# A change to a kernel

A Trainium2 kernel in Tile. Each change is traced through the code before it is run; then its result is given, and at the end why.

## The inputs

From the reference program:

~~~python
kernel_name = 'mk_macaron_d1_jaxref_r8_2745a8'
_drawn_inputs = setup_inputs
def setup_inputs(seed: int=0):
    np.random.seed(seed)
    _w = jnp.asarray
    def _L0_attn_setup():
        import jax, jax.numpy as jnp
        import numpy as np
        import math
        HIDDEN = 256
        NUM_HEADS = 16
        HEAD_SIZE = HIDDEN // NUM_HEADS
        BATCH = 2
        SEQ = 256
        key = jax.random.key(seed)
        k_x, k_wq, k_bq, k_wo, k_bo = jax.random.split(key, 5)
        scale_in = 1.0 / math.sqrt(HIDDEN)
        return {'x': jax.random.normal(k_x, (BATCH, SEQ, HIDDEN), dtype=jnp.float32), 'Wqkv': jax.random.normal(k_wq, (HIDDEN, 3 * HIDDEN), dtype=jnp.float32) * scale_in, 'bqkv': jax.random.normal(k_bq, (3 * HIDDEN,), dtype=jnp.float32) * 0.01, 'Wo': jax.random.normal(k_wo, (HIDDEN, HIDDEN), dtype=jnp.float32) * scale_in, 'bo': jax.random.normal(k_bo, (HIDDEN,), dtype=jnp.float32) * 0.01}
    _L0_attn_in = _L0_attn_setup()
    def _L0_ffn_setup():
        import jax, jax.numpy as jnp
        import numpy as np
        HIDDEN = 256
        N_EXPERTS = 8
        N_SHARED = 2
        TOP_K = 2
        MOE_FF = 176
        SHARED_FF = N_SHARED * MOE_FF
        SCALE = 2.5
        BATCH, SEQ = (2, 128)
        key = jax.random.key(seed)
        ks = jax.random.split(key, 8)
        s = 0.02
        return {'hidden_states': jax.random.normal(ks[0], (BATCH, SEQ, HIDDEN), jnp.float32), 'gate_w': jax.random.normal(ks[1], (N_EXPERTS, HIDDEN), jnp.float32) * s, 'shared_wg': jax.random.normal(ks[2], (SHARED_FF, HIDDEN), jnp.float32) * s, 'shared_wu': jax.random.normal(ks[3], (SHARED_FF, HIDDEN), jnp.float32) * s, 'shared_wd': jax.random.normal(ks[4], (HIDDEN, SHARED_FF), jnp.float32) * s, 'exp_wg': jax.random.normal(ks[5], (N_EXPERTS, MOE_FF, HIDDEN), jnp.float32) * s, 'exp_wu': jax.random.normal(ks[6], (N_EXPERTS, MOE_FF, HIDDEN), jnp.float32) * s, 'exp_wd': jax.random.normal(ks[7], (N_EXPERTS, HIDDEN, MOE_FF), jnp.float32) * s}
    _L0_ffn_in = _L0_ffn_setup()
    _d = {'L0_attn_x': _L0_attn_in['x'], 'L0_attn_Wqkv': _L0_attn_in['Wqkv'], 'L0_attn_bqkv': _L0_attn_in['bqkv'], 'L0_attn_Wo': _L0_attn_in['Wo'], 'L0_attn_bo': _L0_attn_in['bo'], 'L0_ffn_gate_w': _L0_ffn_in['gate_w'], 'L0_ffn_shared_wg': _L0_ffn_in['shared_wg'], 'L0_ffn_shared_wu': _L0_ffn_in['shared_wu'], 'L0_ffn_shared_wd': _L0_ffn_in['shared_wd'], 'L0_ffn_exp_wg': _L0_ffn_in['exp_wg'], 'L0_ffn_exp_wu': _L0_ffn_in['exp_wu'], 'L0_ffn_exp_wd': _L0_ffn_in['exp_wd']}
    _x0 = _d['L0_attn_x']
    _d['L0_attn_x'] = jax.random.normal(jax.random.fold_in(jax.random.key(seed), 1), (4, 512, 256), dtype=_x0.dtype)
    del _x0
    return _d
def setup_inputs(seed=0):
    import zlib
    import numpy as np
    out = dict(_drawn_inputs(seed))
    spreads = {}
    factors = {'L0_attn_bqkv': 4.878,
     'L0_attn_bo': 5.872,
     'L0_ffn_gate_w': 8.569,
     'L0_ffn_shared_wg': 2.893,
     'L0_ffn_shared_wu': 2.862,
     'L0_ffn_shared_wd': 2.857,
     'L0_ffn_exp_wg': 2.721,
     'L0_ffn_exp_wu': 2.692,
     'L0_ffn_exp_wd': 2.679}
    for name, (base, spread) in spreads.items():
        noise = np.random.default_rng([zlib.crc32(name.encode()), seed]).standard_normal(out[name].shape)
        drawn = base * np.exp(spread * noise) if base else spread * noise
        out[name] = jnp.asarray(drawn.astype(out[name].dtype))
    for name, factor in factors.items():
        out[name] = (out[name] * factor).astype(out[name].dtype)
    return out
~~~

## The kernel

This version passes the check below. Parts that the changes do not touch are left out, as marked.

~~~python
from contextlib import ExitStack
import concourse.bass as bass
import concourse.tile as tile
from concourse import mybir
from concourse.masks import make_causal_mask, make_identity, make_lower_triangular
from concourse._compat import with_exitstack
F32 = mybir.dt.float32
I32 = mybir.dt.int32
U32 = mybir.dt.uint32
PE = mybir.EngineType.PE
SP = mybir.EngineType.SP
AF = mybir.ActivationFunctionType
# ... lines 13 to 15 left out
DRAM = bass.MemoryType.DRAM
P = 128
B = 4
S = 512
D = 256
NT = S // P
KD = D // P
H = 16
HD = 16
NG = 4
NH = 2
E = 8
FE = 176
FS = 352
NC = 3
G2 = 2 * FE
FH = FE // 2
T = B * S
W = D + 16
ROWS = T + P
PADROW = E * ROWS
# ... lines 37 to 45 left out
def macaron(ctx: ExitStack, tc: tile.TileContext, x_in, wqkv_in, bqkv_in, wo_in, bo_in, gate_in,
            swg_in, swu_in, swd_in, egu_in, ewd_in, out):
    nc = tc.nc
    const = ctx.enter_context(tc.tile_pool(name="const", bufs=1))
    work = ctx.enter_context(tc.tile_pool(name="work", bufs=2))
    dram = ctx.enter_context(tc.tile_pool(name="dram", bufs=1, space=DRAM))
    ps = ctx.enter_context(tc.tile_pool(name="ps", bufs=2, space=PSUM))
    def pair_of_banks(name):
        return ps.tile([P, 2, S], F32, tag="pair", name=name)
    def bank(name, tag="single"):
        return ps.tile([P, S], F32, tag=tag, name=name)
    def dense(name):
        return bank(name, "dense")
    xs = [const.tile([P, NT, D], F32, name=f"x{b}") for b in range(B)]
# ... lines 60 to 62 left out
    wsg = const.tile([P, KD, FS], F32, name="wsg")
    wsu = const.tile([P, KD, FS], F32, name="wsu")
# ... lines 65 to 70 left out
    bo = const.tile([P, D], F32, name="bo")
    bqk = const.tile([P, 2, NH], F32, name="bqk")
# ... lines 73 to 75 left out
    nc.scalar.dma_start(out=wsg, in_=swg_in.rearrange("(k p) f -> p k f", p=P))
    nc.sync.dma_start(out=wsu, in_=swu_in.rearrange("(k p) f -> p k f", p=P))
# ... lines 78 to 81 left out
    for lo in (0, E * G2 // 2):
        hi = lo + E * G2 // 2
        nc.sync.dma_start(out=wgu[:, :, lo:hi], in_=egu_in[:, lo:hi].rearrange("(k p) f -> p k f", p=P))
# ... lines 85 to 87 left out
    nc.sync.dma_start(out=bv, in_=bqkv_in[2 * D:3 * D].partition_broadcast(P))
    nc.sync.dma_start(out=bo, in_=bo_in.partition_broadcast(P))
    with nc.allow_non_contiguous_dma(reason="512 biases, once"):
        nc.sync.dma_start(out=bqk, in_=bqkv_in[0:2 * D].rearrange("(s h p) -> p s h", s=2, h=NH))
    ident = const.tile([P, P], F32, name="ident")
    make_identity(nc, ident)
    power = const.tile([P, NT], F32, name="power")
    nc.vector.memset(power, -0.5)
    desc = const.tile([P, NT, E], F32, name="desc")
    for e in range(E):
        nc.vector.memset(desc[:, :, e:e + 1], float(E - e))
    triangle = const.tile([P, S], F32, name="triangle")
    nc.gpsimd.memset(triangle, 0.0)
    make_causal_mask(nc, triangle[:, S - P:S], mask_val=DROP)
    later = const.tile([P, P], F32, name="later")
    make_lower_triangular(nc, later, val=1.0, diag=False)
    ones = const.tile([P, P], F32, name="ones")
    nc.gpsimd.memset(ones, 1.0)
    nfloor = const.tile([P, NT], F32, name="nfloor")
    nc.gpsimd.memset(nfloor, -MASKED)
    nc.gpsimd.affine_select(
        out=nfloor, in_=nfloor, compare_op=ALU.not_equal, fill=BIG,
        base=-(S - 1), pattern=[[P, NT]], channel_multiplier=1,
    )
    def numbers(pool, name, pattern, base=0, channel=0):
        t = pool.tile([P] + [n for _, n in pattern], F32, name=name)
        nc.gpsimd.iota(t, pattern=pattern, base=base, channel_multiplier=channel,
                       allow_small_or_imprecise_dtypes=True)
        return t
    token = numbers(const, "token", [[P, B * NT]], channel=1)
    first_row = numbers(const, "first_row", [[0, NT], [ROWS, E]])
    filled = numbers(const, "filled", [[0, E], [P, T // P]])
    block = numbers(const, "block", [[1, NB], [0, E]])
    block_row = numbers(const, "block_row", [[P, NB]])
    blank = const.tile([P, W], F32, name="blank")
    nc.gpsimd.memset(blank, 0.0)
    nc.gpsimd.iota(blank[:, D:D + 1], pattern=[[0, 1]], base=T, channel_multiplier=1,
                   allow_small_or_imprecise_dtypes=True)
    nc.gpsimd.memset(blank[:, D + 1:D + 2], -1.0)
    ticked = const.tile([1, 1], F32, name="ticked")
    dispatched, returned = {}, {}
# ... lines 129 to 161 stand in the diff
            stats[b] = work.tile([P, NT, 2], F32, tag="mv", name="mv", bufs=4)
        for t in tiles:
            st = work.tile([P, 6], F32, tag="st", name="st", bufs=4)
            nc.vector.bn_stats(st, xs[b][:, t, :])
            nc.vector.bn_aggr(stats[b][:, t, :], st)
    def root(b):
        rs = work.tile([P, NT], F32, tag="rs", name="rs", bufs=4)
        nc.gpsimd.tensor_scalar(rs, stats[b][:, :, 1], EPS, None, ALU.add)
        nc.gpsimd.tensor_tensor(rs, rs, power, ALU.pow)
        roots[b] = rs
    def offset(b):
        shift = work.tile([P, NT], F32, tag="nmr", name="nmr", bufs=4)
        nc.vector.scalar_tensor_tensor(shift, stats[b][:, :, 0], -1.0, roots[b], ALU.mult, ALU.mult)
        shifts[b] = shift
    def scale(b, tiles=range(NT), pool=None):
        if tiles[0] == 0:
            normed[b] = (pool or work).tile([P, NT, W], F32, tag="xn", name="xn", bufs=4 if pool else 2)
        for t in tiles:
            nc.scalar.activation(
                normed[b][:, t, 0:D], xs[b][:, t, :], AF.Identity,
                bias=shifts[b][:, t:t + 1], scale=roots[b][:, t:t + 1],
            )
    def transposed(src, k, dst):
        pt = dense("pt")
# ... lines 186 to 188 left out
    rowsT, counts, gates, tops = {}, {}, {}, {}
    moves = {0: [], 2: []}
    backs = {0: [], 2: []}
    SYNC = mybir.DependencyInfo(mybir.DependencyClass.Sync, mybir.DependencyReason.DATA)
    def apart(group, members, ins):
        tc.declare_no_dep(ins, group=group, reason="distinct rows")
        tc.add_to_no_dep_group(group, ins)
        members.append(ins)
    def tick():
        nc.gpsimd.memset(ticked, 0.0)
    def after(ins, others):
        for o in others:
            tc.add_manual_dep(ins, o.name, SYNC, reason="rows written through indices")
    def small(tag, shape=(P, NT, E)):
        return work.tile(list(shape), F32, tag=tag, name=tag)
    def over(v):
        return v.unsqueeze(2).to_broadcast([P, NT, E])
    def logits(b, half):
        if half == 0:
            tops[b] = {"pl": dense("pl")[:, 0:NT * E].rearrange("p (t e) -> p t e", e=E)}
        pl = tops[b]["pl"]
        for t in (2 * half, 2 * half + 1):
            for k in range(KD):
                nc.tensor.matmul(
                    pl[:, t, :], lhsT=rowsT[b][:, k, t * P:(t + 1) * P], rhs=gw[:, k, :],
                    start=(k == 0), stop=(k == KD - 1),
                )
    def sigmoid(b, i):
        r = tops[b]
        if i == 0:
            r["sc"] = small("r_sc")
            nc.vector.tensor_scalar(r["sc"], r["pl"], -80.0, None, ALU.max)
            nc.scalar.activation(r["sc"], r["sc"], AF.Exp, scale=-1.0)
        else:
            nc.vector.tensor_scalar(r["sc"], r["sc"], 1.0, None, ALU.add)
            nc.vector.reciprocal(r["sc"], r["sc"])
    def top(b, n):
# ... lines 226 to 241 left out
    def count(layer, b):
        r = tops[b]
        r["both"] = small("r_both")
        nc.vector.tensor_tensor(r["both"], r["hot"][:, 0], r["hot"][:, 1], ALU.add)
        if b == 0:
            counts[layer] = const.tile([P, B * NT + 1, E], F32, name=f"counts{layer}")
            nc.vector.memset(counts[layer][:, 0], 0.0)
        cum = counts[layer]
        for t in range(NT):
            n = b * NT + t
            nc.vector.tensor_tensor(cum[:, n + 1], cum[:, n], r["both"][:, t], ALU.add)
    def label(b):
        xn = normed[b]
        nc.gpsimd.memset(xn[:, :, D + 2:W], 0.0)
        nc.gpsimd.tensor_copy(xn[:, :, D], token[:, NT * b:NT * (b + 1)])
        nc.gpsimd.tensor_copy(xn[:, :, D + 1], tops[b][0])
    def rank(layer, b):
        r = tops[b]
        cum = counts[layer][:, b * NT:(b + 1) * NT]
        pp = dense("pp")[:, 0:NT * E]
        both = r["both"]
        nc.tensor.matmul(pp, lhsT=later, rhs=both.rearrange("p t e -> p (t e)"), start=True, stop=False)
        nc.tensor.matmul(pp, lhsT=ones, rhs=cum.rearrange("p t e -> p (t e)"), start=False, stop=True)
        row = small("r_row")
        nc.vector.tensor_tensor(row, pp.rearrange("p (t e) -> p t e", e=E), first_row, ALU.add)
        sel = small("r_sel", (P, 2, NT, E))
        nc.vector.tensor_tensor(sel, r["hot"], row.unsqueeze(1).to_broadcast([P, 2, NT, E]), ALU.mult)
        dest = small("r_dest", (P, 2, NT))
        nc.vector.tensor_reduce(dest, sel, AX.X, ALU.add)
        at = r["at"] = work.tile([P, 2, NT], U32, tag="r_at", name="r_at")
        nc.vector.tensor_copy(at, dest)
    def gate(layer, b):
        best = tops[b]["best"]
        den = small("r_den", (P, NT))
        nc.vector.scalar_tensor_tensor(den, best[:, 0], 1e-20, best[:, 1], ALU.add, ALU.add)
        rec = small("r_rec", (P, NT))
        nc.vector.reciprocal(rec, den)
        g = work.tile([P, 2, NT], F32, tag="gate", name="gate", bufs=B + 1)
        nc.vector.scalar_tensor_tensor(
            g, best, 0.5 * SCALE, rec.unsqueeze(1).to_broadcast([P, 2, NT]), ALU.mult, ALU.mult
        )
        gates[layer, b] = g
    def send(layer, b, i):
        t, n = i // 2, i % 2
        at = tops[b]["at"]
        tick()
        apart(f"moved{layer}", moves[layer], nc.gpsimd.indirect_dma_start(
            out=dispatched[layer][:], out_offset=bass.IndirectOffsetOnAxis(ap=at[:, n, t:t + 1], axis=0),
            in_=normed[b][:, t, :], in_offset=None,
        ).ins)
# ... lines 292 to 296 left out
    def plan(fp, layer):
        def small(name, shape, dt=F32):
            return fp.tile(list(shape), dt, tag=name, name=name)
# ... lines 300 to 314 left out
        end = small("p_end", (P, E))
# ... lines 316 to 336 left out
    def experts(fp, layer, table, fill):
# ... lines 338 to 340 left out
        def load(p):
            xb = fp.tile([P, 2, W], F32, tag="xb", name="xb", bufs=5)
            for i, j in enumerate(pairs[p]):
                r = value(rows_i[0:1, j:j + 1], SP, PADROW)
                ins = nc.sync.dma_start(out=xb[:, i], in_=dispatched[layer][bass.ds(r, P), :]).ins
                after(ins, moves[layer])
            xbs[p] = xb
        def turn_rows(p):
# ... lines 349 to 358 left out
            nc.vector.tensor_tensor(
                second[:, 0:n], xb[:, 0:n, D + 1], number[:, j:j + n], ALU.not_equal
            )
            to = fp.tile([P, 2], U32, tag="to", name="to", bufs=6)
            nc.vector.scalar_tensor_tensor(
                to[:, 0:n], second[:, 0:n], float(T), xb[:, 0:n, D], ALU.mult, ALU.add
            )
            ids[p] = to
        def gate_up(p):
            xT, n = xTs.pop(p), len(pairs[p])
            gu = pair_of_banks("gu")
            for i, j in enumerate(pairs[p]):
                o = value(gu_i[0:1, j:j + 1], PE, (E - 1) * G2)
                for k in range(KD):
                    nc.tensor.matmul(
                        gu[:, i, 0:G2], lhsT=xT[:, i, k], rhs=wgu[:, k, bass.ds(o, G2)],
                        start=(k == 0), stop=(k == KD - 1),
                    )
            a = fp.tile([P, 2, FE], F32, tag="ab", name="ab", bufs=2)
            nc.scalar.activation(a[:, 0:n], gu[:, 0:n, 0:FE], AF.Silu)
            hb = fp.tile([P, 2, FE], F32, tag="hb", name="hb", bufs=2)
            nc.vector.tensor_tensor(hb[:, 0:n], a[:, 0:n], gu[:, 0:n, FE:G2], ALU.mult)
            hbs[p] = hb
        def turn_hidden(p):
            hb, n = hbs.pop(p), len(pairs[p])
            pt = dense("ht")[0:FH].rearrange("p (i c q) -> p i c q", i=2, c=2)
# ... lines 385 to 387 left out
            hT = fp.tile([FH, 2, 2, P], F32, tag="hT", name="hT", bufs=2)
            nc.vector.tensor_copy(hT[:, 0:n], pt[:, 0:n])
            hTs[p] = hT
        def down(p):
            hT, n, to = hTs.pop(p), len(pairs[p]), ids.pop(p)
            py = bank("yb").rearrange("p (i d) -> p i d", d=D)
            for i, j in enumerate(pairs[p]):
                o = value(d_i[0:1, j:j + 1], PE, (E - 1) * D)
                for c in range(2):
                    nc.tensor.matmul(
                        py[:, i], lhsT=hT[:, i, c], rhs=wd[:, c, bass.ds(o, D)],
                        start=(c == 0), stop=(c == 1),
                    )
            y = fp.tile([P, 2, D], F32, tag="yb", name="yb", bufs=3)
            nc.scalar.copy(y[:, 0:n], py[:, 0:n])
            for i in range(n):
                tick()
                apart(f"back{layer}", backs[layer], nc.gpsimd.indirect_dma_start(
                    out=returned[layer][:], out_offset=bass.IndirectOffsetOnAxis(ap=to[:, i:i + 1], axis=0),
                    in_=y[:, i], in_offset=None, bounds_check=2 * T - 1, oob_is_err=False,
                ).ins)
        AHEAD = 3
        N = len(pairs)
        for p in range(AHEAD):
            load(p)
        for s in range(N + 3):
            if s + AHEAD < N:
                load(s + AHEAD)
            for f, p in ((turn_rows, s), (gate_up, s - 1), (turn_hidden, s - 2), (down, s - 3)):
# ... lines 417 to 434 stand in the diff
                xs[b][:, t], fetched[layer, b][:, n, t], gates[layer, b][:, n, t:t + 1], xs[b][:, t],
                ALU.mult, ALU.add,
            )
    def weighted(layer, b, i):
        t, n = i // 2, i % 2
        y = fetched[layer, b][:, n, t]
        nc.scalar.mul(y, y, gates[layer, b][:, n, t:t + 1])
    def joined(layer, b, i):
# ... lines 443 to 476 stand in the diff
                m = rows_of(c)
                nc.tensor.matmul(
# ... lines 479 to 487 stand in the diff
    def attention(ap, beside):
        xnTs, qs, ks, mxs, oTs, prs, os = {}, {}, {}, {}, {}, {}, {}
        wes, sums, ats, aTs, avs = {}, {}, {}, {}, {}
        def turn_in(b, k):
            if k == 0:
                xnTs[b] = work.tile([P, KD, S], F32, tag="xnT", name="xnT")
            transposed(normed[b], k, xnTs[b])
        def project(b, half, s):
            xnT = xnTs[b]
            pq = dense("pq")
            for k in range(KD):
                c0 = s * D + half * P
                nc.tensor.matmul(
                    pq, lhsT=wqkv[:, k, c0:c0 + P], rhs=xnT[:, k, :], start=(k == 0), stop=(k == KD - 1)
                )
            name = ("qT", "kT")[s]
            to = ap.tile([P, 2, S], F32, tag=name, name=name, bufs=3)
            for v in range(2):
                if s == 0:
                    nc.vector.tensor_scalar(
                        to[:, v], pq, qscale[:, v:v + 1], qbias[:, v, half:half + 1], ALU.mult, ALU.add
                    )
                else:
                    nc.scalar.activation(
                        to[:, v], pq, AF.Identity, bias=kbias[:, v, half:half + 1], scale=own[:, v:v + 1]
                    )
            (qs, ks)[s][b, half] = to
        def values(b, i):
            xnT = xnTs[b]
            pv = dense("pv").rearrange("p (n d) -> p n d", d=D)
            for n in range(2):
                t = 2 * i + n
                for k in range(KD):
                    nc.tensor.matmul(
                        pv[:, n], lhsT=xnT[:, k, t * P:(t + 1) * P],
                        rhs=wqkv[:, k, 2 * D:3 * D], start=(k == 0), stop=(k == KD - 1),
                    )
            for n in range(2):
                nc.vector.tensor_tensor(
                    va[:, 2 * i + n, :, 1:1 + HD], pv[:, n].rearrange("p (h d) -> p h d", d=HD),
                    bv.rearrange("p (h d) -> p h d", d=HD), ALU.add,
                )
        def behind(b):
            bh = ap.tile([P, 2, H, 1 + HD], F32, tag="behind", name="behind")
            live = va[:, :, :, 0:1 + HD]
            nc.gpsimd.tensor_tensor(bh[:, 1], live[:, 2], live[:, 3], ALU.add)
            nc.gpsimd.tensor_tensor(bh[:, 0], live[:, 1], bh[:, 1], ALU.add)
            sums[b] = [bh[:, 0], bh[:, 1], live[:, 3]]
        def bias(b, q):
            xv = xs[b][:, 2 * q:2 * q + 2]
            nc.gpsimd.tensor_tensor(xv, xv, bo.unsqueeze(1).to_broadcast([P, 2, D]), ALU.add)
        def rows(r):
            return slice(32 * r, 32 * r + 32)
        def max_pair(w, pair):
            b, g, t = w // 16, w // 4 % 4, TILES[w % 4]
            half, v, n = g // 2, g % 2, (t + 1) * P
            if w % 16 == 0 and pair == 0:
                mxs[b] = ap.tile([P, NT, H], F32, tag="mx", name="mx", bufs=2)
# ... lines 546 to 571 left out
        def exp_pair(w, pair):
            b, g, c = w // 16, w // 4 % 4, w % 4
            half, v, n = g // 2, g % 2, S - c * P
# ... lines 575 to 589 left out
        def weigh(j, part):
            b, g = j // 4, j % 4
            if part == 0:
                avs[j] = dense("av")
            av = avs[j]
            for c in (2 * part, 2 * part + 1):
                pr = prs.pop(4 * j + c)
                for r in range(4):
                    nc.tensor.matmul(
                        av[rows(r), c * P:S], lhsT=va[:, c, 4 * g + r, :], rhs=pr[:, r],
                        start=(c == 0), stop=(c == NT - 1),
                    )
            if part == 1:
                if g == 0:
                    oTs[b] = ap.tile([P, NG, S], F32, tag="oT", name="oT")
                nc.scalar.copy(oTs[b][:, g, :], av)
        def masked_weight(b):
            we = ap.tile([P, NT, H], F32, tag="we", name="we", bufs=1)
            nc.vector.scalar_tensor_tensor(
                we, mxs[b], -1.0, nfloor.unsqueeze(2).to_broadcast([P, NT, H]), ALU.mult, ALU.min
            )
            nc.vector.tensor_scalar(we, we, -MASKED, MASKED, ALU.min, ALU.add)
            nc.scalar.activation(we, we, AF.Exp)
            wes[b] = we
            os[b] = ap.tile([P, NT, H, 1 + HD], F32, tag="o", name="o")
        def masked(b, t):
            pw = dense("pw")[:, 0:H * (1 + HD)].rearrange("p (h d) -> p h d", d=1 + HD)
            nc.tensor.matmul(pw, lhsT=later, rhs=va[:, t, :, 0:1 + HD], start=True, stop=(t == NT - 1))
            if t < NT - 1:
                nc.tensor.matmul(pw, lhsT=ones, rhs=sums[b][t], start=False, stop=True)
            nc.vector.tensor_tensor(
                os[b][:, t], pw, wes[b][:, t].unsqueeze(2).to_broadcast([P, H, 1 + HD]), ALU.mult
            )
        def normalize(b, t):
            if t == 0:
                ats[b] = ap.tile([P, NT, D], F32, tag="at", name="at")
            pa = dense("pa")
            for g in range(NG):
                nc.tensor.transpose(pa[:, g * P:(g + 1) * P], oTs[b][:, g, t * P:(t + 1) * P], ident)
            o = os[b][:, t]
            nc.vector.tensor_tensor(o, o, pa.rearrange("p (h d) -> p h d", d=32)[:, :, 0:1 + HD], ALU.add)
            rc = ap.tile([P, H], F32, tag="rc", name="rc", bufs=2)
            nc.vector.reciprocal(rc, o[:, :, 0])
            nc.vector.tensor_tensor(
                ats[b][:, t].rearrange("p (h d) -> p h d", d=HD), o[:, :, 1:1 + HD],
                rc.unsqueeze(2).to_broadcast([P, H, HD]), ALU.mult,
            )
        def turn(b, k):
            if k == 0:
                aTs[b] = work.tile([P, KD, S], F32, tag="fT", name="aT")
            transposed(ats[b], k, aTs[b])
        def output(b, i):
            aT = aTs[b]
            py = dense("py").rearrange("p (j d) -> p j d", d=D)
            for n in range(2):
                t = 2 * i + n
                for k in range(KD):
                    nc.tensor.matmul(
                        py[:, n], lhsT=aT[:, k, t * P:(t + 1) * P], rhs=wo[:, k, :],
                        start=(k == 0), stop=(k == KD - 1),
                    )
            xv = xs[b][:, 2 * i:2 * i + 2]
            nc.vector.tensor_tensor(xv, xv, py, ALU.add)
        def at_round(s, f, *args):
            beside.setdefault(s, []).append((f, args))
# ... lines 655 to 815 stand in the diff
    import concourse.bacc as bacc
    from concourse.bass_utils import run_bass_kernel_spmd
    a = {k.split("_", 1)[1]: np.asarray(v) for k, v in inputs.items()}
    heads = np.arange(D).reshape(NH, 4, 2, HD).transpose(0, 2, 1, 3).reshape(D)
    cols = np.concatenate([np.arange(2 * D), 2 * D + heads])
    given = {
        "x": a["attn_x"],
        "wqkv": a["attn_Wqkv"][:, cols],
        "bqkv": a["attn_bqkv"][cols],
        "wo": a["attn_Wo"][heads],
        "bo": a["attn_bo"],
        "gate": a["ffn_gate_w"].T,
        "swg": a["ffn_shared_wg"].T,
        "swu": a["ffn_shared_wu"].T,
        "swd": a["ffn_shared_wd"].T,
        "egu": np.concatenate([a["ffn_exp_wg"], a["ffn_exp_wu"]], axis=1).reshape(E * G2, D).T,
        "ewd": a["ffn_exp_wd"].transpose(2, 0, 1).reshape(FE, E * D),
    }
    nc = bacc.Bacc("TRN2", target_bir_lowering=False, num_devices=1)
    arrays, args = {}, []
    for name, v in given.items():
        v = np.ascontiguousarray(v)
        arrays[f"in_{name}"] = v
        args.append(nc.dram_tensor(f"in_{name}", v.shape, mybir.dt.from_np(v.dtype), kind="ExternalInput").ap())
    args.append(nc.dram_tensor("out", (B, S, D), F32, kind="ExternalOutput").ap())
    with tile.TileContext(nc) as tc:
        macaron(tc, *args)
    r = run_bass_kernel_spmd(nc, [arrays], core_ids=[0])
    return r.results[0]["out"]
~~~

## The check

Each version is built for the chip and then run in the instruction-level simulator with its race detector on. The run must end, and the outputs must be finite and agree with the reference within bounds. A version can fail by a data race, a semaphore race, a deadlock, NaN or inf, wrong values, a read of memory that it has not written, or a refusal by the build. The simulator fills memory that was never written with NaN and refuses most reads of bytes that still belong to an earlier tile. Tile gives a tile its slot at its first write; tiles of one tag take their slots in the order in which the code first writes them, while other ready work may be reordered; a deadlock over slots is found when the kernel is built.

## Change 1, to the kernel above

~~~diff
--- before.py
+++ after.py
@@ -129,33 +129,31 @@
     for layer in (0, 2):
         dispatched[layer] = dram.tile([PADROW + P, W], F32, name=f"dispatched{layer}")
         returned[layer] = dram.tile([2 * T, D], F32, name=f"returned{layer}")
-        nc.gpsimd.dma_start(out=dispatched[layer][PADROW:PADROW + P, :], in_=blank)
+        nc.scalar.dma_start(out=dispatched[layer][PADROW:PADROW + P, :], in_=blank)
+    va = const.tile([P, NT, H, 32], F32, name="va")
+    spread = [const.tile([P, NT, 4, 32], F32, name=f"spread{v}") for v in range(2)]
+    own = const.tile([P, 2], F32, name="own")
+    extra = const.tile([P, 2], F32, name="extra")
+    qscale = const.tile([P, 2], F32, name="qscale")
+    qbias = const.tile([P, 2, NH], F32, name="qbias")
+    kbias = const.tile([P, 2, NH], F32, name="kbias")
+    def blanks():
+        nc.gpsimd.memset(va, 0.0)
+        nc.gpsimd.memset(va[:, :, :, 0:1], 1.0)
+        for v in range(2):
+            nc.gpsimd.memset(spread[v], 0.0)
     def constants():
-        own = const.tile([P, 2], F32, name="own")
-        extra = const.tile([P, 2], F32, name="extra")
         blocks = ident.rearrange("p (r c) -> p r c", c=32)
         for v in range(2):
             nc.vector.tensor_reduce(own[:, v:v + 1], blocks[:, :, 16 * v:16 * v + 16], AX.XY, ALU.add)
             at0 = 16 * (1 - v)
             nc.vector.tensor_reduce(extra[:, v:v + 1], blocks[:, :, at0:at0 + 1], AX.XY, ALU.add)
-        qscale = const.tile([P, 2], F32, name="qscale")
         nc.vector.tensor_scalar(qscale, extra, -0.25, 0.25, ALU.mult, ALU.add)
-        qbias = const.tile([P, 2, NH], F32, name="qbias")
-        kbias = const.tile([P, 2, NH], F32, name="kbias")
         for v in range(2):
             nc.vector.tensor_scalar(qbias[:, v], bqk[:, 0], qscale[:, v:v + 1], None, ALU.mult)
             nc.vector.tensor_scalar(
                 kbias[:, v], bqk[:, 1], own[:, v:v + 1], extra[:, v:v + 1], ALU.mult, ALU.add
             )
-        va = const.tile([P, NT, H, 32], F32, name="va")
-        nc.gpsimd.memset(va, 0.0)
-        nc.gpsimd.memset(va[:, :, :, 0:1], 1.0)
-        spread = []
-        for v in range(2):
-            t = const.tile([P, NT, 4, 32], F32, name=f"spread{v}")
-            nc.gpsimd.memset(t, 0.0)
-            spread.append(t)
-        return own, extra, qscale, qbias, kbias, va, spread
     stats, roots, shifts, normed = {}, {}, {}, {}
     def measure(b, tiles=range(NT)):
         if tiles[0] == 0:
@@ -417,18 +415,20 @@
                 if 0 <= p < N:
                     f(p)
             if s >= N:
-                fill.pop(0)()
+                fill()
     fetched = {}
     def fetch(layer, b, pool=None):
         ys = fetched[layer, b] = (pool or work).tile(
-            [P, 2, NT, D], F32, tag="ys", name="ys", bufs=3 if pool else 1
+            [P, 2, NT, D], F32, tag="ys", name="ys", bufs=B if pool else 1
         )
-        for n in range(2):
-            lo = n * T + b * S
-            ins = nc.sync.dma_start(
-                out=ys[:, n], in_=returned[layer][lo:lo + S, :].rearrange("(t p) d -> p t d", p=P)
-            ).ins
-            after(ins, backs[layer])
+        for q in range(NT // 2):
+            for n in range(2):
+                lo = n * T + b * S + 2 * q * P
+                ins = nc.sync.dma_start(
+                    out=ys[:, n, 2 * q:2 * q + 2],
+                    in_=returned[layer][lo:lo + 2 * P, :].rearrange("(t p) d -> p t d", p=P),
+                ).ins
+                after(ins, backs[layer])
     def merge(layer, b, t):
         for n in range(2):
             nc.vector.scalar_tensor_tensor(
@@ -443,34 +443,40 @@
         t, n = i // 2, i % 2
         nc.gpsimd.tensor_tensor(xs[b][:, t], xs[b][:, t], fetched[layer, b][:, n, t], ALU.add)
     def store(b, q):
-        nc.sync.dma_start(
+        nc.scalar.dma_start(
             out=out[b, 2 * q * P:(2 * q + 2) * P, :].rearrange("(n p) d -> p n d", p=P),
             in_=xs[b][:, 2 * q:2 * q + 2],
         )
-    hs = {}
-    def shared(b, i):
+    hs, pending, waiting = {}, [], []
+    PIECES = 2 * NC + 2
+    def shared(b, i, wide):
         xnT = rowsT[b]
         if i < 2 * NC:
-            c, i = i // 2, i % 2
+            c, up = i // 2, i % 2
             m = rows_of(c)
-            gs = dense("gs")
-            w = (wsg, wsu)[i]
+            if not wide:
+                gs = dense("gs")
+            elif up:
+                gs = hs[b, c, "pair"][:, 1]
+            else:
+                hs[b, c, "pair"] = pair_of_banks("gs")
+                gs = hs[b, c, "pair"][:, 0]
+            w = (wsg, wsu)[up]
             for k in range(KD):
                 nc.tensor.matmul(
                     gs[:m], lhsT=w[:, k, c * P:c * P + m], rhs=xnT[:, k, :],
                     start=(k == 0), stop=(k == KD - 1),
                 )
-            if i == 0:
-                h = work.tile([P, S], F32, tag="h", name="h", bufs=NC + 1)
+            def gated():
+                h = hs[b, c] = work.tile([P, S], F32, tag="h", name="h", bufs=NC + 1)
                 nc.scalar.activation(h[:m], gs[:m], AF.Tanh, scale=0.5)
                 nc.vector.scalar_tensor_tensor(h[:m], h[:m], 1.0, gs[:m], ALU.add, ALU.mult)
-                hs[b, c] = h
-            else:
+            def times():
                 h = hs[b, c]
                 nc.vector.tensor_tensor(h[:m], h[:m], gs[:m], ALU.mult)
-            return
+            return times if up else gated
         q = i - 2 * NC
-        po = dense("po").rearrange("p (i d) -> p i d", d=D)
+        po = (bank("po") if wide else dense("po")).rearrange("p (i d) -> p i d", d=D)
         for i in range(2):
             t = 2 * q + i
             for c in range(NC):
@@ -479,9 +485,20 @@
                     po[:, i, :], lhsT=hs[b, c][:m, t * P:(t + 1) * P], rhs=wsd[:m, c, :],
                     start=(c == 0), stop=(c == NC - 1),
                 )
-        xv = xs[b][:, 2 * q:2 * q + 2, :]
-        nc.vector.scalar_tensor_tensor(xv, po, 0.25, xv, ALU.mult, ALU.add)
-    PIECES = 2 * NC + 2
+        def added():
+            xv = xs[b][:, 2 * q:2 * q + 2, :]
+            nc.vector.scalar_tensor_tensor(xv, po, 0.25, xv, ALU.mult, ALU.add)
+        return added
+    def flush():
+        while pending:
+            pending.pop(0)()
+    def fill(wide=False, lag=1):
+        flush()
+        pending.append(shared(*waiting.pop(0), wide))
+        if not lag:
+            flush()
+    def wait_with(b):
+        waiting.extend((b, i) for i in range(PIECES))
     LEAD = 10
     PER = 2 * NT
     TILES = [3, 2, 1, 0]
@@ -655,161 +672,266 @@
         NW = 16 * B
         for b in range(B):
             r0 = 4 * PER * b
+            last = b == B - 1
+            if b > 0:
+                for s, f, *args in (
+                    (-17, turn_in, 0), (-16, turn_in, 1),
+                    (-14, project, 0, 0), (-13, project, 0, 1), (-4, project, 1, 0), (-3, project, 1, 1),
+                    (4, values, 0), (5, values, 1),
+                ):
+                    at_round(r0 + s, f, b, *args)
             for s, f, *args in (
-                (-26, turn_in, 0), (-25, turn_in, 1),
-                (-14, project, 0, 0), (-13, project, 0, 1), (-4, project, 1, 0), (-3, project, 1, 1),
-                (4, values, 0), (5, values, 1), (7, behind), (9, bias, 0), (11, bias, 1),
-                (22, masked_weight),
+                (7, behind), (9, bias, 0), (11, bias, 1), (22, masked_weight),
                 (24, masked, 0), (26, masked, 1), (28, masked, 2), (30, masked, 3),
-                (37, normalize, 0), (38, normalize, 1), (39, normalize, 2), (41, normalize, 3),
-                (44, turn, 0), (45, turn, 1), (50, output, 0), (52, output, 1),
             ):
                 at_round(r0 + s, f, b, *args)
+            if not last:
+                for s, f, *args in (
+                    (36, normalize, 0), (37, normalize, 1), (38, normalize, 2), (39, normalize, 3),
+                    (41, turn, 0), (42, turn, 1), (44, output, 0), (45, output, 1),
+                ):
+                    at_round(r0 + s, f, b, *args)
         for j in range(4 * B):
             at_round(PER * j + PER - 1 - LEAD, spread_out, j)
             at_round(PER * j - 2, shift, j)
-            at_round(PER * j + 8, weigh, j, 0)
-            at_round(PER * j + 10, weigh, j, 1)
-        for s in range(min(beside), max(beside) + 1):
-            u = s + LEAD
-            if 0 <= u < 2 * NW:
-                max_pair(u // 2, u % 2)
-            if 0 <= s < 2 * NW:
-                exp_pair(s // 2, 1 - s % 2)
-            for f, args in beside.get(s, []):
-                f(*args)
-    def turn_out(b, k, pool=None):
+            if j < 4 * B - 1:
+                at_round(PER * j + 8, weigh, j, 0)
+                at_round(PER * j + 10, weigh, j, 1)
+        def run(first, end):
+            for s in range(first, end):
+                u = s + LEAD
+                if 0 <= u < 2 * NW:
+                    max_pair(u // 2, u % 2)
+                if 0 <= s < 2 * NW:
+                    exp_pair(s // 2, 1 - s % 2)
+                for f, args in beside.get(s, []):
+                    f(*args)
+        def wide():
+            fill(True)
+        fetch(0, 0)
+        for _ in range(5):
+            wide()
+        for t in (0, 1):
+            merge(0, 0, t)
+            measure(0, (t,))
+        for i in range(NT, 2 * NT):
+            weighted(0, 0, i)
+            joined(0, 0, i)
+        measure(0, (2, 3))
+        root(0)
+        wide()
+        wide()
+        offset(0)
+        scale(0)
+        wide()
+        for k in range(KD):
+            turn_in(0, k)
+        project(0, 0, 0)
+        project(0, 0, 1)
+        wide()
+        project(0, 1, 0)
+        project(0, 1, 1)
+        flush()
+        for i in range(2):
+            values(0, i)
+        run(-LEAD, 2 * NW)
+        b, j = B - 1, 4 * B - 1
+        count(2, b - 1)
+        label(b - 1)
+        weigh(j, 0)
+        wide()
+        weigh(j, 1)
+        rank(2, b - 1)
+        for i in range(2 * NT):
+            send(2, b - 1, i)
+        wide()
+        gate(2, b - 1)
+        for t in range(NT):
+            normalize(b, t)
+            if t % 2:
+                wide()
+        for k in range(KD):
+            turn(b, k)
+        wide()
+        for i in range(2):
+            output(b, i)
+            wide()
+            measure(b, (2 * i, 2 * i + 1))
+    def turn_out(b, k, pool=None, tag="fT"):
         if k == 0:
-            rowsT[b] = (pool or work).tile([P, KD, S], F32, tag="fT", name="fT", bufs=B - 1 if pool else 2)
+            rowsT[b] = (pool or work).tile([P, KD, S], F32, tag=tag, name="fT", bufs=B - 1 if pool else 2)
         transposed(normed[b], k, rowsT[b])
-    kept = dram.tile([2, P, KD, S], F32, name="kept")
+    def start(fp):
+        def turned(b):
+            for k in range(KD):
+                turn_out(b, k, None if b == B - 1 else fp)
+        def scored(b):
+            for half in range(2):
+                logits(b, half)
+        def choose(b):
+            sigmoid(b, 1)
+            for n in range(2):
+                top(b, n)
+            count(0, b)
+            label(b)
+        def scatter(b):
+            rank(0, b)
+            for i in range(2 * NT):
+                send(0, b, i)
+            gate(0, b)
+        def wide(n):
+            for _ in range(n):
+                fill(True)
+        for b in range(B):
+            wait_with(b)
+        measure(0)
+        root(0)
+        measure(1, (0, 1))
+        offset(0)
+        scale(0, pool=fp)
+        measure(1, (2, 3))
+        root(1)
+        blanks()
+        turned(0)
+        offset(1)
+        scale(1, pool=fp)
+        scored(0)
+        measure(2)
+        root(2)
+        sigmoid(0, 0)
+        turned(1)
+        choose(0)
+        offset(2)
+        scale(2, pool=fp)
+        wide(3)
+        rank(0, 0)
+        measure(3)
+        root(3)
+        for i in range(2 * NT):
+            send(0, 0, i)
+        gate(0, 0)
+        scored(1)
+        sigmoid(1, 0)
+        wide(2)
+        choose(1)
+        wide(1)
+        turned(2)
+        offset(3)
+        scale(3, pool=fp)
+        scatter(1)
+        scored(2)
+        sigmoid(2, 0)
+        wide(1)
+        choose(2)
+        wide(1)
+        turned(3)
+        scatter(2)
+        scored(3)
+        sigmoid(3, 0)
+        wide(3)
+        choose(3)
+        wide(1)
+        scatter(3)
+        table = plan(fp, 0)
+        wide(1)
+        constants()
+        wide(7)
+        return table
+    kept = dram.tile([P, KD, S], F32, name="kept")
     def keep(b):
-        nc.sync.dma_start(out=kept[b], in_=rowsT[b])
+        nc.sync.dma_start(out=kept, in_=rowsT[b])
     def fetch_kept(b):
         rowsT[b] = work.tile([P, KD, S], F32, tag="xnT", name="kT")
-        nc.sync.dma_start(out=rowsT[b], in_=kept[b])
-    def run_shared(b, pieces=range(PIECES)):
-        for i in pieces:
-            shared(b, i)
-    def pieces_of(b):
-        return [lambda i=i: shared(b, i) for i in range(PIECES)]
+        nc.sync.dma_start(out=rowsT[b], in_=kept)
     with tc.manual_schedule():
         with tc.tile_pool(name="experts0", bufs=1) as fp:
-            def first(b):
-                offset(b)
-                scale(b, pool=fp)
-                for k in range(KD):
-                    turn_out(b, k, None if b == B - 1 else fp)
-                for half in range(2):
-                    logits(b, half)
-            def choose(b):
-                sigmoid(b, 0)
-                sigmoid(b, 1)
-                top(b, 0)
-                top(b, 1)
-                count(0, b)
-                label(b)
-            def scatter(b):
-                rank(0, b)
-                for i in range(2 * NT):
-                    send(0, b, i)
-                gate(0, b)
-            measure(0)
-            root(0)
-            measure(1)
-            root(1)
-            first(0)
-            first(1)
-            choose(0)
-            measure(2)
-            root(2)
-            run_shared(0, range(0, 2))
-            choose(1)
-            first(2)
-            scatter(0)
-            measure(3)
-            root(3)
-            run_shared(0, range(2, 4))
-            choose(2)
-            first(3)
-            scatter(1)
-            run_shared(0, range(4, PIECES))
-            choose(3)
-            scatter(2)
-            run_shared(1, range(0, 2))
-            own, extra, qscale, qbias, kbias, va, spread = constants()
-            scatter(3)
-            table = plan(fp, 0)
-            run_shared(1, range(2, PIECES))
-            run_shared(2)
-            fill = pieces_of(B - 1)
-            experts(fp, 0, table, fill)
+            experts(fp, 0, start(fp), fill)
         beside = {}
         def at_round(s, f, *args):
             beside.setdefault(s, []).append((f, args))
-        for i, f in enumerate(fill):
-            at_round(-60 + 2 * i, f)
-        for b in range(B):
+        for b in range(1, B):
             r0 = 8 * NT * b
-            at_round(-62 if b == 0 else -26 if b == 1 else r0 - 52, fetch, 0, b)
-            if b < 2:
-                for t in range(NT):
-                    at_round((-58 if b == 0 else -12) + t, merge, 0, b, t)
-            else:
+            at_round(r0 - 41, fetch, 0, b)
+            for i in range(2 * NT):
+                at_round(r0 - 36 + i, weighted, 0, b, i)
+                at_round(r0 - 35 + i, joined, 0, b, i)
+            for t in range(NT):
+                at_round(r0 - 28 + t, measure, b, (t,))
+            at_round(r0 - 24, root, b)
+            at_round(r0 - 22, offset, b)
+            for i in range(2):
+                at_round(r0 - 20 + i, scale, b, (2 * i, 2 * i + 1))
+        for b in range(B - 1):
+            r0 = 8 * NT * b
+            for t in range(NT):
+                at_round(r0 + 46 + t, measure, b, (t,))
+            at_round(r0 + 50, root, b)
+            at_round(r0 + 52, offset, b)
+            for i in range(2):
+                at_round(r0 + 53 + i, scale, b, (2 * i, 2 * i + 1))
+                at_round(r0 + 55 + i, turn_out, b, i)
+                at_round(r0 + 58 + i, logits, b, i)
+            at_round(r0 + 60, sigmoid, b, 0)
+            at_round(r0 + 61, sigmoid, b, 1)
+            at_round(r0 + 62, top, b, 0)
+            at_round(r0 + 63, top, b, 1)
+            if b < B - 2:
+                at_round(r0 + 64, count, 2, b)
+                at_round(r0 + 64, label, b)
+                at_round(r0 + 66, rank, 2, b)
                 for i in range(2 * NT):
-                    at_round(r0 - 50 + i, weighted, 0, b, i)
-                    at_round(r0 - 49 + i, joined, 0, b, i)
-            start = r0 - 38
-            for t in range(NT):
-                at_round(start + t, measure, b, (t,))
-            at_round(start + 4, root, b)
-            at_round(start + 6, offset, b)
-            for i in range(2):
-                at_round(start + 8 + i, scale, b, (2 * i, 2 * i + 1))
-            last = b == B - 1
-            for t in range(NT):
-                at_round(r0 + 54 + t, measure, b, (t,))
-            at_round(r0 + 58, root, b)
-            at_round(r0 + 60, offset, b)
-            for i in range(2):
-                at_round(r0 + 61 + i, scale, b, (2 * i, 2 * i + 1))
-                at_round(r0 + 64 + i, turn_out, b, i)
-                at_round(r0 + 68 + i, logits, b, i)
-            if b < 2:
-                at_round(r0 + 67, keep, b)
-                at_round(125 + b, fetch_kept, b)
-            at_round(r0 + 70, sigmoid, b, 0)
-            at_round(r0 + 71, sigmoid, b, 1)
-            at_round(r0 + 72, top, b, 0)
-            at_round(r0 + 73, top, b, 1)
-            at_round(r0 + 74, count, 2, b)
-            at_round(r0 + 74, label, b)
-            at_round(r0 + 76, rank, 2, b)
-            for i in range(2 * NT):
-                at_round(r0 + 77 + (0 if last else i), send, 2, b, i)
-            at_round(r0 + 86, gate, 2, b)
-        for i, s in enumerate((133, 135, 137, 139, 141, 143, 147, 149)):
-            at_round(s, shared, 2, i)
-        for i, s in enumerate((151, 155, 157, 161, 163, 167, 170, 172)):
-            at_round(s, shared, 0, i)
+                    at_round(r0 + 67 + i, send, 2, b, i)
+                at_round(r0 + 76, gate, 2, b)
+        at_round(59, wait_with, 0)
+        for s in (63, 65, 67, 72, 75, 79, 80, 82):
+            at_round(s, fill, False, 0)
+        at_round(89, keep, 1)
+        at_round(104, fetch_kept, 1)
+        at_round(117, wait_with, 1)
+        for s in (118, 121, 124, 125, 126, 127):
+            at_round(s, fill, True)
+        at_round(127, wait_with, 2)
+        at_round(127, wait_with, 3)
         with tc.tile_pool(name="attention", bufs=1) as ap:
             attention(ap, beside)
         with tc.tile_pool(name="experts2", bufs=1) as fp:
+            b = B - 1
+            root(b)
+            offset(b)
+            scale(b)
+            for k in range(KD):
+                turn_out(b, k, tag="xnT")
+            for half in range(2):
+                logits(b, half)
+            sigmoid(b, 0)
+            fill(True)
+            sigmoid(b, 1)
+            for n in range(2):
+                top(b, n)
+            count(2, b)
+            label(b)
+            for _ in range(3):
+                fill(True)
+            rank(2, b)
+            for i in range(2 * NT):
+                send(2, b, i)
+            gate(2, b)
             table = plan(fp, 2)
-            run_shared(3)
-            fill = pieces_of(1)
+            while len(waiting) > 3:
+                fill(True)
             experts(fp, 2, table, fill)
+            flush()
             for b in range(B):
-                if b < 3:
-                    fetch(2, b, fp)
-            for f in fill:
-                f()
+                fetch(2, b, fp)
             for b in range(B):
-                if b == 3:
-                    fetch(2, b, fp)
                 for q in range(NT // 2):
-                    for t in (2 * q, 2 * q + 1):
-                        merge(2, b, t)
+                    merge(2, b, 2 * q)
+                    if q == 0:
+                        merge(2, b, 1)
+                    else:
+                        for i in (2 * NT - 2, 2 * NT - 1):
+                            weighted(2, b, i)
+                            joined(2, b, i)
                     store(b, q)
 def kernel(**inputs):
     import numpy as np
~~~

### Trace

1. The hunks, in order.
- The pad write of `dispatched` moves from the gpsimd queue to the scalar queue. `va`, `spread`, `own`, `extra`, `qscale`, `qbias` and `kbias` become outer const tiles, and `blanks()` does the memsets.
- `experts` calls `fill()` instead of `fill.pop(0)()`.
- `fetch` splits into two-tile DMAs, with `bufs=B` in a pool.
- `store` goes to the scalar queue.
- `shared` takes `wide` and returns a closure for its elementwise part. PSUM tags are "pair", "single" or "dense". New `pending`, `waiting`, `flush`, `fill` and `wait_with`.
- The attention rounds are re-timed, with a prologue before and an epilogue after `run`.
- `turn_out` gains `tag`. `start(fp)` replaces the inline front. `kept` holds one batch.
- The `experts2` part gains a routing front for b=3 and a new merge tail.

2. Who writes the moved const tiles? `blanks()` runs in `start` after `root(1)`, and `constants()` runs after `plan(fp, 0)`. The first readers in `attention` are `project(0,0,0)` (`qscale`, `qbias`), `project(0,0,1)` (`kbias`, `own`), `behind(0)` (`va`) and the spread rounds. Both writers come earlier under the same names. Closed.

3. Does the pad rows' new queue lose an order? `load` reads `dispatched[layer]`, a Tile DRAM tile. The pad write is outside the no-dep group `moved{layer}`, so Tile still orders it against the read. The DMA moves from a gpsimd queue to a scalar one without cast or accumulate, which is legal by the Trainium skill's DMA page.

4. Count the fills.
- Layer 0: `wait_with` for 4 batches gives 32 pieces. `start` calls wide 3+2+1+1+1+3+1+1+7 = 20 times. `experts` fills 3 (s = N, N+1, N+2), leaving 9. The attention prologue does 5+2+1+1 = 9. Empty, as needed.
- Rounds: `wait_with(0)` at 59, eight fills at 63 to 82. `wait_with(1)` at 117, six fills at 118 to 127, then batches 2 and 3 are added at 127: 18 left. The epilogue fills 1+1+2+1+2 = 7, leaving 11. `experts2` fills 1+3, leaving 7; the while loop does 4, leaving 3; `experts` does 3. No pop from an empty list.

5. Are `rowsT` slots alive at the reads? Tag fT, two slots: aT0 (41), fT0 (55), aT1 (73), fT1 (87), aT2 (105), fT2 (119), aT3. fT0 is read until 82 and replaced no earlier than 87. fT1 is read by `keep` at 89 and by logits at 90 and 91, and replaced at 119. Tag xnT: xnT2 is last read at 69, and kT at 104 takes its slot. fT3 takes xnT3's slot, last read at 101. b3's first piece comes after `turn_out(3)`. All hold.

6. `xn` with two slots: A2 (44), F0 (53), A3 (76), F1 (85), F2 (117). F0 is sent by 74, and F1 by 106. F3 comes after F1 is sent. `ys` with one slot: fetch b=2 at 23, with the last `joined` of b=1 at 4. Holds.

7. Rounds outside `run(-10, 128)`? The lowest is `fetch` for b=1 at -9. The highest are `top(2, 1)` at 127 and the fill at 127. `count`, `label`, `rank` and `send` for b=2, and the final `weigh(15)`, stand after `run`. Nothing is dropped.

8. The "pair" tag has two slots of two banks: 4 banks, plus 2 single and 2 dense, making 8. A wide gate piece does `hs[b, c, "pair"] = pair_of_banks("gs")`. Its readers are the closures, issued by the next `flush()`. In rounds 118 to 127 pair A (118, 121) has its `times` flushed at 124, and pair C at 126 takes A's slot. `max_pair` ends at u=127, that is s=117, so no max round follows. `exp_pair`'s tag stands in left-out lines.

9. What is pending when `experts(fp, 0, ...)` starts? Twenty pieces were taken, and the last is index 19: b=2, i=3, an up piece. `fill(True)` ends with `pending.append(...)` and lag=1, so its `times` is not issued. It reads `hs[2, 1, "pair"][:, 1]`. No flush stands between `wide(7)` and the expert loop.

10. Run the expert loop. `gate_up(0)` takes `pair_of_banks("gu")`: of the two slots, one belonged to b2 c=0 (its `times` is issued, so it is free) and the other is held by b2 c=1. So gu0 takes the free one. `gate_up(1)` needs the next slot in tag order, b2 c=1's, which is released only after `times`. In the code `times` comes with the first `fill()`, at `if s >= N`, after `gate_up(N - 1)`. N exceeds 2: the 4096 routed rows fill at least 32 blocks if taken 128 at a time.

11. Can another order save it? `times` needs only its finished matmul and h, so it is ready work that a reordering scheduler could hoist. But the whole region is under `with tc.manual_schedule():`, with work hand-placed in rounds, and `fill(False, 0)` empties its "dense" bank at once. Under code order, VectorE has turn_rows and gate_up(1)'s product ahead of `times`. The product waits on gu1's matmuls, those wait on the slot, and the slot waits on `times`: a cycle. The semantics of `manual_schedule` are not printed, so this is likely, not certain.

12. The same at layer 2: the last while-loop fill is b3 i=4, and its `gated` is pending on a pair slot as `experts(fp, 2, ...)` starts. gu1 again follows a tile whose reader is issued only at `s >= N`, after `gate_up(N - 1)`.

13. Other places, briefly. Non-wide i=5 after a wide i=4 uses a dense bank, and `times` reads `hs[3, 2]`, which `gated` writes first. The mixed merge tail adds each (t, n) once: t=0, 1, 2 by `merge`, t=3 by i=6 and 7. `ys` grows by 8 KiB per partition in `experts2`; the total cannot be formed from the printed lines.

14. Forecast: values, slots and counts close everywhere except the pair slot carried into the expert loop. With code order kept, the second expert pair waits on a reader queued behind it, and the build finds the cycle at layer 0 first. Should the scheduler hoist the ready `times`, the rest reads as sound.

Verdict before the run: it deadlocks (chance of passing: 40 in 100).

### Result

The version deadlocked.

~~~text
DeadlockException: Deadlock detected!
Tile pw_3527 (needed by I-3528, InstMatmult from kernel.py::634) is waiting for a slot of tag 'dense' of pool 'ps' (bufs=2); all of that tag's slots are held by av_3488, pl_3522.
If the tiles on a line above must be live at the same time, raise bufs= for their tag or give some of them another tag.
  line 963, in kernel: with tile.TileContext(nc) as tc:
~~~

## Trying a fix

`pw` in `masked` finds both `dense` banks held by `av` and `pl`. `weigh` opens `av` at 8j + 8 and closes it at 8j + 10. Change 1 moves `logits` to `r0 + 58`, which for b=0 is round 58. That round lists `logits(0, 0)`, then `masked(1, 1)` at 32 + 26, then `weigh(6, 1)`. So `pl` is open until `sigmoid` at 60, `av` from 56 still awaits its closing matmuls, and both releases stand behind `pw` on TensorE. Four matmuls separate `pl_3522` from `pw_3527`, as in half 0. Rounds 90 and 122 repeat it. The old start, `r0 + 68`, missed `av`. Starting `logits` one round later parts the two tiles. Steps 9 to 12 describe the same slip on "pair"; this message names none of it, but a `flush()` before each expert loop removes the dependence on reordering.

~~~diff
--- before.py
+++ after.py
@@ -837,4 +837,5 @@
         constants()
         wide(7)
+        flush()
         return table
     kept = dram.tile([P, KD, S], F32, name="kept")
@@ -871,5 +872,5 @@
                 at_round(r0 + 53 + i, scale, b, (2 * i, 2 * i + 1))
                 at_round(r0 + 55 + i, turn_out, b, i)
-                at_round(r0 + 58 + i, logits, b, i)
+                at_round(r0 + 59 + i, logits, b, i)
             at_round(r0 + 60, sigmoid, b, 0)
             at_round(r0 + 61, sigmoid, b, 1)
@@ -920,4 +921,5 @@
             while len(waiting) > 3:
                 fill(True)
+            flush()
             experts(fp, 2, table, fill)
             flush()
~~~

`pl` now lives in rounds 59 and 60 of its batch, after `av` closes at 58; in round 60 the second `logits` half is listed before `sigmoid`, and `masked` comes after both. Every other printed `dense` tile in the rounds is read at once, so two banks suffice. The flushes change no count of pieces and add no tile. Left-out users of the banks, the space in `experts2` and a later hidden fault remain risks. Chance of passing: 72 in 100.

The patched version passed the check.

The run confirms that starting `logits` at `r0 + 59` cures the deadlock; nothing was run on a chip. The flushes release neither `av` nor `pl`. "the same slip on "pair"" and "removes the dependence on reordering" are false: `gate_up(1)` can take the slot of `gate_up(0)`, whose readers come earlier in the code. They mend no fault and give up the one-piece lag before each expert loop. The forecast guessed at left-out bank users.

## Why change 1 failed

The deciding rule, from the message, is that a tile waits when all its tag's slots are held; if work that must run before they are freed stands behind that tile's first write on the same engine, and the engine keeps code order, neither slot comes free. The main body registers its rounds before `attention` does, and there `masked` is registered before the `weigh` loop. The earlier kernel had `logits` at r0+68 and r0+69, between `weigh` pairs at 64/66 and 72/74, with `masked` over by 62.

On a chip. The build stops while the instructions are being ordered, so no program exists and nothing reaches a chip.

On a chip. The build stops while the instructions are being ordered, so no program exists and nothing reaches a chip.

The trace in hindsight. Right outcome by a wrong cause: the trace blamed "pair"; the message names "dense". Step 10 decided it and is false: "needs the next slot in tag order". The message requires all slots held, and gu1 can take gu0's slot after gu0's product. The cycle of steps 11 and 12 therefore falls. The first run agrees: `pw` stands after the layer 0 expert loop in the code, and the message names no "pair" tile. Step 14's "slots and counts close everywhere except the pair slot" is false: `av`, `pl` and `pw` were never counted together. The fill counts of step 4 (20, 3, 9; then 7, 4, 4, 3) recount correctly. Step 5's "fT0 is read until 82" is not exact: the fills at 80 and 82 are pieces 6 and 7, which read `hs`, so the last read of fT0 is at 79; the step's conclusion stands. Step 11 rested on a guess about `manual_schedule`, step 13's space on unprinted lines; the patched version's build leaves no space refusal.

To carry over. When a hand-placed schedule is re-timed, list for every round the live tiles of each pool tag in registration order, including those whose last reader comes later in the same round or in a later round, and compare with `bufs`.
